# Reworking same-engine synchronisation: removing the extra constant-semaphore waits across the Pool, DVE and PE stages

A Trainium2 kernel in raw Bass, reviewed for correctness before it was run.

## The reference

~~~python
import numpy as np
import jax
import jax.numpy as jnp
def _softmax(x, axis=-1):
    return jax.nn.softmax(x, axis=axis)
def _gelu(x):
    return jax.nn.gelu(x, approximate=True)
def _silu(x):
    return jax.nn.silu(x)
def _sigmoid(x):
    return jax.nn.sigmoid(x)
def _layernorm(x, axis=-1, eps=1e-05):
    m = jnp.mean(x, axis=axis, keepdims=True)
    v = jnp.var(x, axis=axis, keepdims=True)
    return (x - m) / jnp.sqrt(v + eps)
def _scatter_add(tgt, idx, src, axis=0):
    return tgt.at[idx].add(src)
def _segment_sum(src, seg, n):
    return jax.ops.segment_sum(src, seg, n)
kernel_name = 'mk_seq_preln_d1_jaxref_r8_19cc88'
def setup_inputs(seed: int=0):
    np.random.seed(seed)
    _w = jnp.asarray
    def _L0_attn_setup():
        import jax, jax.numpy as jnp
        import numpy as np
        B, T, D = (32, 256, 128)
        key = jax.random.key(seed)
        ks = jax.random.split(key, 5)
        b1 = float(np.sqrt(6.0 / (D + D)))
        b2 = float(np.sqrt(6.0 / (D + 1)))
        return {'x': jax.random.normal(ks[0], (B, T, D), dtype=jnp.float32), 'W1': jax.random.uniform(ks[1], (D, D), minval=-b1, maxval=b1, dtype=jnp.float32), 'b1_': jnp.zeros((D,), dtype=jnp.float32), 'W2': jax.random.uniform(ks[2], (1, D), minval=-b2, maxval=b2, dtype=jnp.float32), 'b2_': jnp.zeros((1,), dtype=jnp.float32)}
    _L0_attn_in = _L0_attn_setup()
    def _L0_ffn_setup():
        import jax, jax.numpy as jnp
        import numpy as np
        B, L, D = (4, 128, 128)
        E, H, K = (16, 64, 8)
        EPS = 1e-12
        def _l2norm(v, axis=-1):
            n = jnp.sqrt(jnp.sum(v * v, axis=axis, keepdims=True))
            return v / jnp.maximum(n, EPS)
        if __name__ == '__main__':
            out = reference(**setup_inputs())
            print(out.shape)
        key = jax.random.key(seed)
        ks = jax.random.split(key, 8)
        s = lambda fan_in: 1.0 / np.sqrt(fan_in)
        return {'x': jax.random.normal(ks[0], (B, L, D), jnp.float32), 'gate_w': jax.random.normal(ks[1], (E, D), jnp.float32) * s(D), 'w_gate': jax.random.normal(ks[2], (E, D, H), jnp.float32) * s(D), 'w_up': jax.random.normal(ks[3], (E, D, H), jnp.float32) * s(D), 'w_down': jax.random.normal(ks[4], (E, H, D), jnp.float32) * s(H), 'sw_gate': jax.random.normal(ks[5], (D, H), jnp.float32) * s(D), 'sw_up': jax.random.normal(ks[6], (D, H), jnp.float32) * s(D), 'sw_down': jax.random.normal(ks[7], (H, D), jnp.float32) * s(H)}
    _L0_ffn_in = _L0_ffn_setup()
    _d = {'L0_attn_x': _L0_attn_in['x'], 'L0_attn_W1': _L0_attn_in['W1'], 'L0_attn_b1_': _L0_attn_in['b1_'], 'L0_attn_W2': _L0_attn_in['W2'], 'L0_attn_b2_': _L0_attn_in['b2_'], 'L0_ffn_gate_w': _L0_ffn_in['gate_w'], 'L0_ffn_w_gate': _L0_ffn_in['w_gate'], 'L0_ffn_w_up': _L0_ffn_in['w_up'], 'L0_ffn_w_down': _L0_ffn_in['w_down'], 'L0_ffn_sw_gate': _L0_ffn_in['sw_gate'], 'L0_ffn_sw_up': _L0_ffn_in['sw_up'], 'L0_ffn_sw_down': _L0_ffn_in['sw_down']}
    _x0 = _d['L0_attn_x']
    _d['L0_attn_x'] = jax.random.normal(jax.random.fold_in(jax.random.key(seed), 1), (4, 1024, 128), dtype=_x0.dtype)
    del _x0
    return _d
def reference(L0_attn_x, L0_attn_W1, L0_attn_b1_, L0_attn_W2, L0_attn_b2_, L0_ffn_gate_w, L0_ffn_w_gate, L0_ffn_w_up, L0_ffn_w_down, L0_ffn_sw_gate, L0_ffn_sw_up, L0_ffn_sw_down):
    def _L0_attn_ref(x, W1, b1_, W2, b2_):
        import jax, jax.numpy as jnp
        import numpy as np
        B, T, D = (32, 256, 128)
        h = jnp.tanh(jnp.einsum('btd,ed->bte', x, W1) + b1_)
        s = jnp.einsum('bte,oe->bto', h, W2) + b2_
        m = jnp.max(s, axis=1, keepdims=True)
        e = jnp.exp(s - m)
        num = jnp.cumsum(e * x, axis=1)
        den = jnp.cumsum(e, axis=1)
        context = num / den
        return context
    def _L0_ffn_ref(x, gate_w, w_gate, w_up, w_down, sw_gate, sw_up, sw_down):
        import jax, jax.numpy as jnp
        import numpy as np
        B, L, D = (4, 128, 128)
        E, H, K = (16, 64, 8)
        EPS = 1e-12
        def _l2norm(v, axis=-1):
            n = jnp.sqrt(jnp.sum(v * v, axis=axis, keepdims=True))
            return v / jnp.maximum(n, EPS)
        if __name__ == '__main__':
            out = reference(**setup_inputs())
            print(out.shape)
        b, l, d = x.shape
        xf = x.reshape(-1, d)
        logits = _l2norm(xf) @ _l2norm(gate_w).T
        scores = jax.nn.sigmoid(logits)
        topk_scores, topk_idx = jax.lax.top_k(scores, K)
        topk_w = topk_scores / jnp.sum(topk_scores, axis=-1, keepdims=True)
        combine = jnp.sum(jax.nn.one_hot(topk_idx, E, dtype=xf.dtype) * topk_w[..., None], axis=1)
        g = jnp.einsum('nd,edh->neh', xf, w_gate)
        u = jnp.einsum('nd,edh->neh', xf, w_up)
        y = jnp.einsum('neh,ehd->ned', jax.nn.silu(g) * u, w_down)
        routed = jnp.einsum('ned,ne->nd', y, combine)
        shared = jax.nn.silu(xf @ sw_gate) * (xf @ sw_up) @ sw_down
        return (routed + shared).reshape(b, l, d)
    x = L0_attn_x
    x = x + _L0_attn_ref(_layernorm(x, axis=-1), L0_attn_W1, L0_attn_b1_, L0_attn_W2, L0_attn_b2_)
    x = x + _L0_ffn_ref(_layernorm(x, axis=-1), L0_ffn_gate_w, L0_ffn_w_gate, L0_ffn_w_up, L0_ffn_w_down, L0_ffn_sw_gate, L0_ffn_sw_up, L0_ffn_sw_down)
    return x
_drawn_inputs = setup_inputs
def setup_inputs(seed=0):
    import zlib
    import numpy as np
    out = dict(_drawn_inputs(seed))
    spreads = {'L0_attn_b1_': (0.0, 0.717)}
    factors = {}
    for name, (base, spread) in spreads.items():
        noise = np.random.default_rng([zlib.crc32(name.encode()), seed]).standard_normal(out[name].shape)
        drawn = base * np.exp(spread * noise) if base else spread * noise
        out[name] = jnp.asarray(drawn.astype(out[name].dtype))
    for name, factor in factors.items():
        out[name] = (out[name] * factor).astype(out[name].dtype)
    return out
~~~

## The kernel before

This version passed the check below.

Parts that the change does not touch are left out, as marked.

~~~python
import concourse.bass as bass
from concourse import mybir
from contextlib import ExitStack
B, T, D = 4, 1024, 128
E, H, K = 16, 64, 8
P = 128
HALF = T // 2
TILES = HALF // P
PAIRS = E // 2
CHUNKS = 1 + PAIRS
STEPS = 2 * CHUNKS
LAG = 2
EPS = 1e-5
NORM_EPS = 1e-12
GU = 2 * H + 2 * E * H
GATE = slice(2 * H, 2 * H + E * H)
UP = slice(2 * H + E * H, GU)
STAGES = {
    0: [("route", 0, 0), ("weigh", 0, 1)],
    1: [("scan", 0, 1), ("collect", -1, 1)],
    2: [("out", -1, 1)],
    3: [("attend", 0, 1), ("stats1", 1, 0)],
# ... lines 23 to 37 left out
FIRST_STAGES = [
    ("small_weights", 0), ("stats1", 0), ("norm1", 0), ("stats1", 1), ("norm1", 1),
    ("spread1", 0), ("hidden", 0), ("score", 0), ("spread1", 1), ("shared_weights", 0), ("hidden", 1),
    ("score", 1), ("softmax", 0), ("gate_weights", 0), ("sums", 0), ("weigh", 0), ("scan", 0), ("denominator", 0),
    ("attend", 0), ("norm2", 0), ("up_weights", 0), ("spread2", 0), ("logits", 0), ("gates", 0), ("down_weights", 0),
]
HEAD = 3
def attention_moe_kernel(nc: bass.Bass, x, w1, b1, w2, b2, gate_w, w_gate, w_up, w_down,
# ... lines 46 to 48 left out
    ALU = mybir.AluOpType
    ACT = mybir.ActivationFunctionType
    AX = mybir.AxisListType
    from concourse import bass_isa
    ctx = ExitStack()
    with ctx:
        def sb(name, shape, dt=f32):
            return ctx.enter_context(nc.sbuf_tensor(name, shape, dt))
        def pb(name):
            return ctx.enter_context(nc.psum_tensor(name, [P, HALF], f32))
        def sem(name):
            return ctx.enter_context(nc.semaphore(name))
        def word(ap):
            return ap.bitcast(f32)
        ident = sb("ident", [P, P])
        upto_sb = sb("upto_sb", [P, P])
        ones = sb("ones", [P, P])
# ... lines 66 to 85 left out
        minus_half = sb("minus_half", [P, TILES])
        zeros = sb("zeros", [P, HALF])
        def pair(name, shape, dt=f32):
            return [sb(f"{name}{h}", shape, dt) for h in range(2)]
        x_in = pair("x_in", [P, TILES, D])
        x_res = pair("x_res", [P, TILES, D])
        xn = pair("xn", [P, TILES, D])
        bn1, bn2 = pair("bn1_", [P, TILES, 6]), pair("bn2_", [P, TILES, 6])
        mv1, mv2 = pair("mv1_", [P, TILES, 2]), pair("mv2_", [P, TILES, 2])
        var_eps1, var_eps2 = pair("var_eps1_", [P, TILES]), pair("var_eps2_", [P, TILES])
        neg_mean1, neg_mean2 = pair("neg_mean1_", [P, TILES]), pair("neg_mean2_", [P, TILES])
        rstd1, rstd2 = pair("rstd1_", [P, TILES]), pair("rstd2_", [P, TILES])
        shift1, shift2 = pair("shift1_", [P, TILES]), pair("shift2_", [P, TILES])
        var512 = pair("var512_", [P, TILES])
        xf_norm = pair("xf_norm", [P, TILES])
        xf_norm2 = pair("xf_norm2_", [P, TILES])
        xf_norm3 = pair("xf_norm3_", [P, TILES])
        half_inv = pair("half_inv", [P, TILES])
        xnt_hi, xnt_lo = sb("xnt_hi", [P, HALF], f32r), sb("xnt_lo", [P, HALF], f32r)
        hid = sb("hid", [P, HALF])
        score_row = pair("score_row", [1, HALF])
        score = sb("score", [P, 2 * TILES])
        top = sb("top", [P, 1])
        top_all = sb("top_all", [P, 1])
        below = sb("below", [P, 2 * TILES])
        weight = sb("weight", [P, 2 * TILES])
        tile_sums = sb("tile_sums", [P, 2 * TILES + 1])
        inv_den = sb("inv_den", [P, 2 * TILES])
        xw = sb("xw", [P, TILES, D])
        num_t = pair("num_t", [P, HALF])
        xf = sb("xf", [P, TILES, D])
        xft_hi, xft_lo = pair("xft_hi", [P, HALF], f32r), pair("xft_lo", [P, HALF], f32r)
        logit_t = sb("logit_t", [E, HALF])
        tanh_half = sb("tanh_half", [P, TILES, E])
        gate = sb("gate", [P, TILES, E])
        best = sb("best", [P, TILES, K])
        struck = sb("struck", [P, TILES, E])
        chosen = sb("chosen", [P, TILES, E])
        best_sum = sb("best_sum", [P, TILES])
# ... lines 125 to 142 left out
        BANK = {}
        for stage, first, second in (
                ("spread1", ps_b, ps_a), ("hidden", ps_b, ps_a), ("score", ps_b, ps_a), ("softmax", ps_a, None),
                ("denominator", ps_b, None), ("scan", ps_a, ps_b), ("attend", ps_a, ps_b), ("spread2", ps_b, ps_a),
                ("logits", ps_a, ps_a), ("gates", ps_a, ps_b), ("route", ps_a, ps_b), ("out", ps_b, ps_a)):
            BANK[stage, 0], BANK[stage, 1] = first, second
        names = """ident_in small_in gwt_in select_in shared_in gate_in up_in down_in
            consts_set w1t_ps w1t_split gw_squared gw_scaled gw_unit_set gwt_ps gwt_split gwt_zeroed
            select_set shared_hi shared_lo gu_hi_set gu_lo_set dn_hi_set dn_lo_set
            stats1_dve stats1_set scale1_pool scale1_set xn_set xnt_ps xnt_hi_set xnt_lo_set
            hid_ps hid_set score_ps score_row_set score_cols_ps score_dve top_set weight_pool
            weight_set sums_set den_ps inv_den_set xw_set xwt_ps num_set num_ps attended
            stats2_dve stats2_set scale2_pool scale2_set half_inv_set xf_set xft_ps xft_hi_set
            xft_lo_set logit_ps logit_set logit_cols_ps tanh_set route_dve comb_set comb_ps
            comb_t_set gate_ready up_ready comb_ready silu_set prod_set hfull_set h_hi_set
            h_lo_set shared_lo_set down_done y_set out_ps result_set""".split()
        s = {n: sem(n) for n in names}
        x_in_loaded = [sem("x_in_loaded0"), sem("x_in_loaded1")]
        x_res_loaded = [sem("x_res_loaded0"), sem("x_res_loaded1")]
        stored = [sem("stored0"), sem("stored1")]
        block = ctx.enter_context(nc.Block())
        def half_no(b, h):
            return 2 * b + h
        def chunk_no(b, h, i):
            return STEPS * b + CHUNKS * h + i
        def wait(eng, name, value):
            if not isinstance(value, int) or value > 0:
                eng.wait_ge(s[name], value)
        def by_itself(eng):
            eng.wait_ge(s["consts_set"], 5)
        def run(step, stages, eng, stages_first=False):
            for name, h in FIRST_STAGES:
                if name in stages:
                    stages[name](0, h)
            def steps(b, first, last, before=True, after=True):
                for n in range(first, last):
                    if not stages_first:
                        step(b, n // CHUNKS, n % CHUNKS)
                    for name, ahead, h in STAGES[n]:
                        if name in stages and (ahead != -1 or before) and (ahead != 1 or after):
                            stages[name](b + ahead, h)
                    if stages_first:
                        step(b, n // CHUNKS, n % CHUNKS)
            steps(0, 0, HEAD, before=False)
            with eng.Fori(0, B - 1) as b:
                steps(b, HEAD, STEPS)
                steps(b + 1, 0, HEAD)
            steps(B - 1, HEAD, STEPS, after=False)
        def tile(t):
            return slice(t * P, (t + 1) * P)
        @block.sync
        def _(sp):
            def rows(src, b, h):
                return src[b, h * HALF:(h + 1) * HALF, :].rearrange("(t p) d -> p t d", p=P)
            sp.dma_start(x_in[0][:], rows(x, 0, 0)).then_inc(x_in_loaded[0], 16)
            sp.dma_start(x_in[1][:], rows(x, 0, 1)).then_inc(x_in_loaded[1], 16)
# ... lines 199 to 213 left out
            with sp.Fori(0, B - 1) as b:
# ... lines 215 to 217 left out
                for h in range(2):
                    store_and_reload(b, h, True)
            for h in range(2):
                store_and_reload(B - 1, h, False)
# ... lines 222 to 224 left out
        def _(act):
            act.dma_start(ident[:], identity).then_inc(s["ident_in"], 16)
            act.dma_start(w1_sb[:], w1).then_inc(s["small_in"], 16)
            act.dma_start(gw_sb[:], gate_w).then_inc(s["gwt_in"], 16)
# ... lines 229 to 256 left out
            def spread1(b, h):
                act.wait_ge(s["xnt_ps"], half_no(b, h) + 1)
                nc.scalar.copy(xnt_hi[:], BANK["spread1", h][:]).then_inc(s["xnt_hi_set"], 1)
            def hidden(b, h):
                act.wait_ge(s["hid_ps"], half_no(b, h) + 1)
                nc.scalar.activation(hid[:], BANK["hidden", h][:], ACT.Tanh, bias=b1_col[:, 0:1]).then_inc(s["hid_set"], 1)
            def weigh(b, h):
                n = half_no(b, h)
# ... lines 265 to 270 left out
            def norm2(b, h):
                n = half_no(b, h)
                act.wait_ge(s["scale2_set"], n + 1)
                wait(act, "xft_ps", n)
                for t in range(TILES):
# ... lines 276 to 278 left out
            def spread2(b, h):
                act.wait_ge(s["xft_ps"], half_no(b, h) + 1)
                nc.scalar.copy(xft_hi[h][:], BANK["spread2", h][:]).then_inc(s["xft_hi_set"], 1)
            def logits(b, h):
                act.wait_ge(s["logit_ps"], half_no(b, h) + 1)
                nc.scalar.copy(logit_t[:], BANK["logits", h][0:E, :]).then_inc(s["logit_set"], 1)
            def gates(b, h):
                n = half_no(b, h)
                act.wait_ge(s["logit_cols_ps"], n + 1)
                act.wait_ge(s["half_inv_set"], n + 1)
                wait(act, "comb_set", n)
                for t in range(TILES):
                    last = nc.scalar.activation(tanh_half[:, t, :], BANK["gates", h][:, t * E:(t + 1) * E],
                                                ACT.Tanh, scale=half_inv[h][:, t:t + 1])
                last.then_inc(s["tanh_set"], 1)
            def route(b, h):
                act.wait_ge(s["comb_ps"], half_no(b, h) + 1)
                nc.scalar.copy(comb_t[h][:], BANK["route", h][0:2 * E, :]).then_inc(s["comb_t_set"], 1)
            def hidden_high(b, h, i):
                if i == 0:
# ... lines 299 to 304 left out
            def before(b, h, i):
                return (b, h, i - 1) if i else ((b, 0, CHUNKS - 1) if h else (b - 1, 1, CHUNKS - 1))
            def step(b, h, i):
                c = chunk_no(b, h, i)
# ... lines 309 to 318 left out
            run(step, {"shared_weights": shared_weights, "gate_weights": gate_weights, "up_weights": up_weights,
                       "down_weights": down_weights, "norm1": norm1, "spread1": spread1, "hidden": hidden,
                       "weigh": weigh, "norm2": norm2, "spread2": spread2, "logits": logits, "gates": gates,
                       "route": route, "collect": collect}, act)
            hidden_high(B - 1, 1, CHUNKS - 1)
            collect(B - 1, 1)
        @block.gpsimd
        def _(pool):
            nc.gpsimd.memset(euler[:], 2.718281828459045).then_inc(s["consts_set"], 1)
            nc.gpsimd.memset(minus_half[:], -0.5).then_inc(s["consts_set"], 1)
            nc.gpsimd.memset(ones[:], 1.0).then_inc(s["consts_set"], 1)
            nc.gpsimd.memset(zeros[:], 0.0).then_inc(s["consts_set"], 1)
            nc.gpsimd.memset(tile_sums[:, 0:1], 0.0).then_inc(s["consts_set"], 1)
            nc.gpsimd.memset(gwt[:], 0.0).then_inc(s["gwt_zeroed"], 1)
            pool.wait_ge(s["consts_set"], 5)
            def small_weights(b, h):
                pool.wait_ge(s["gw_squared"], 2)
                nc.gpsimd.tensor_tensor(gw_inv[:], gw_n2[:], minus_half[0:E, 0:1], ALU.pow).then_inc(s["gw_scaled"], 1)
            def stats1(b, h):
                n = half_no(b, h)
                pool.wait_ge(s["stats1_set"], n + 1)
                nc.gpsimd.tensor_tensor(rstd1[h][:], var_eps1[h][:], minus_half[:], ALU.pow).then_inc(s["scale1_pool"], 1)
                pool.wait_ge(s["scale1_pool"], n + 1)
                nc.gpsimd.tensor_tensor(shift1[h][:], neg_mean1[h][:], rstd1[h][:], ALU.mult).then_inc(s["scale1_set"], 1)
            def softmax(b, h):
                by_itself(pool)
                pool.wait_ge(s["top_set"], b + 1)
                nc.gpsimd.partition_all_reduce(top_all[:], top[:], P, bass_isa.ReduceOp.max).then_inc(s["weight_pool"], 1)
                by_itself(pool)
                pool.wait_ge(s["weight_pool"], 2 * b + 1)
                nc.gpsimd.tensor_scalar(below[:], score[:], top_all[:, 0:1], None, ALU.subtract).then_inc(s["weight_pool"], 1)
                pool.wait_ge(s["weight_pool"], 2 * b + 2)
                wait(pool, "xw_set", 2 * b)
                nc.gpsimd.tensor_tensor(weight[:], euler[:], below[:], ALU.pow).then_inc(s["weight_set"], 1)
            def attend(b, h):
                n = half_no(b, h)
                pool.wait_ge(s["stats2_set"], n + 1)
                nc.gpsimd.tensor_tensor(rstd2[h][:], var_eps2[h][:], minus_half[:], ALU.pow).then_inc(s["scale2_pool"], 1)
                pool.wait_ge(s["scale2_pool"], 4 * n + 1)
                nc.gpsimd.tensor_tensor(shift2[h][:], neg_mean2[h][:], rstd2[h][:], ALU.mult).then_inc(s["scale2_set"], 1)
                nc.gpsimd.tensor_tensor(xf_norm[h][:], var512[h][:], rstd2[h][:], ALU.mult).then_inc(s["scale2_pool"], 1)
                pool.wait_ge(s["scale2_pool"], 4 * n + 2)
                nc.gpsimd.tensor_tensor(xf_norm2[h][:], xf_norm[h][:], rstd2[h][:], ALU.mult).then_inc(s["scale2_pool"], 1)
                by_itself(pool)
                pool.wait_ge(s["scale2_pool"], 4 * n + 3)
                nc.gpsimd.tensor_scalar(xf_norm3[h][:], xf_norm2[h][:], 4 * NORM_EPS ** 2, None, ALU.max).then_inc(s["scale2_pool"], 1)
                pool.wait_ge(s["scale2_pool"], 4 * n + 4)
                nc.gpsimd.tensor_tensor(half_inv[h][:], xf_norm3[h][:], minus_half[:], ALU.pow).then_inc(s["half_inv_set"], 1)
            def hidden_low(b, h, i):
                if i == 0:
                    return
                pool.wait_ge(s["h_hi_set"], chunk_no(b, h, i) + 1)
                nc.gpsimd.tensor_tensor(h_lo[i % 3][:], hfull[(CHUNKS * h + i) % 2][:], word(h_hi[i % 3][:]),
                                        ALU.subtract).then_inc(s["h_lo_set"], 1)
            def step(b, h, i):
                if i:
                    hidden_low(b, h, i - 1)
                elif not (isinstance(b, int) and b == 0 and h == 0):
                    hidden_low(*((b, 0) if h else (b - 1, 1)), CHUNKS - 1)
            run(step, {"small_weights": small_weights, "stats1": stats1, "softmax": softmax, "attend": attend}, pool)
            hidden_low(B - 1, 1, CHUNKS - 1)
        @block.vector
        def _(dve):
            def low(out_, whole, hi, name):
                return nc.vector.tensor_tensor(out_, whole, word(hi), ALU.subtract).then_inc(s[name], 1)
            def small_weights(b, h):
                dve.wait_ge(s["gwt_in"], 16)
                nc.vector.scalar_tensor_tensor(out=gw_sq[:], in0=gw_sb[:], scalar=1.0, in1=gw_sb[:], op0=ALU.mult,
                                               op1=ALU.mult).then_inc(s["gw_squared"], 1)
                dve.wait_ge(s["gw_squared"], 1)
                nc.vector.tensor_reduce(gw_inv[:], gw_sq[:], AX.X, ALU.add).then_inc(s["gw_unit_set"], 1)
                dve.wait_ge(s["gw_unit_set"], 1)
                nc.vector.tensor_scalar(gw_n2[:], gw_inv[:], NORM_EPS ** 2, None, ALU.max).then_inc(s["gw_squared"], 1)
                dve.wait_ge(s["w1t_ps"], 1)
                nc.vector.tensor_copy(w1t[:], ps_a[:, 0:P]).then_inc(s["w1t_split"], 1)
# ... lines 394 to 397 left out
                dve.wait_ge(s["gw_scaled"], 1)
                nc.vector.tensor_scalar(gw_unit[:], gw_sb[:], gw_inv[:, 0:1], None, ALU.mult).then_inc(s["gw_unit_set"], 1)
                dve.wait_ge(s["gwt_zeroed"], 1)
                dve.wait_ge(s["gwt_ps"], 1)
# ... lines 402 to 406 left out
            def shared_weights(b, h):
                dve.wait_ge(s["shared_hi"], 1)
                low(gu_lo[:, 0:2 * H], gu_sb[:, 0:2 * H], gu_hi[:, 0:2 * H], "shared_lo")
            def gate_weights(b, h):
                dve.wait_ge(s["gu_hi_set"], 1)
                low(gu_lo[:, GATE], gu_sb[:, GATE], gu_hi[:, GATE], "gu_lo_set")
            def up_weights(b, h):
                dve.wait_ge(s["gu_hi_set"], 2)
                low(gu_lo[:, UP], gu_sb[:, UP], gu_hi[:, UP], "gu_lo_set")
            def down_weights(b, h):
                dve.wait_ge(s["dn_hi_set"], 1)
                low(dn_lo[:], dn_sb[:], dn_hi[:], "dn_lo_set")
            def moments(src, bn, mv, chain, n):
                for t in range(TILES):
                    last = nc.vector.bn_stats(bn[:, t, :], src[:, t, :])
                last.then_inc(s[chain], 1)
                by_itself(dve)
                dve.wait_ge(s[chain], 2 * n + 1)
                for t in range(TILES):
                    last = nc.vector.bn_aggr(mv[:, t, :], bn[:, t, :])
                last.then_inc(s[chain], 1)
                dve.wait_ge(s[chain], 2 * n + 2)
            def stats1(b, h):
                n = half_no(b, h)
                dve.wait_ge(x_in_loaded[h], 16 * b + 16)
                wait(dve, "xn_set", n - 1)
                moments(x_in[h], bn1[h], mv1[h], "stats1_dve", n)
                nc.vector.tensor_scalar(neg_mean1[h][:], mv1[h][:, :, 0], -1.0, None, ALU.mult)
                nc.vector.tensor_scalar(var_eps1[h][:], mv1[h][:, :, 1], EPS, None, ALU.add).then_inc(s["stats1_set"], 1)
            def spread1(b, h):
                dve.wait_ge(s["xnt_hi_set"], half_no(b, h) + 1)
                low(xnt_lo[:], BANK["spread1", h][:], xnt_hi[:], "xnt_lo_set")
            def score_stage(b, h):
                n = half_no(b, h)
                dve.wait_ge(s["score_ps"], n + 1)
                if h == 0:
                    wait(dve, "score_cols_ps", b)
                nc.vector.tensor_scalar(score_row[h][:], BANK["score", h][0:1, :], b2_sb[0:1, 0:1], None,
                                        ALU.add).then_inc(s["score_row_set"], 1)
            def softmax(b, h):
                dve.wait_ge(s["score_cols_ps"], b + 1)
                wait(dve, "weight_set", b)
                nc.vector.tensor_copy(score[:], BANK["softmax", 0][:, 0:2 * TILES]).then_inc(s["score_dve"], 1)
                dve.wait_ge(s["score_dve"], b + 1)
                nc.vector.tensor_reduce(top[:], score[:], AX.X, ALU.max).then_inc(s["top_set"], 1)
            def sums(b, h):
                dve.wait_ge(s["weight_set"], b + 1)
                nc.vector.tensor_tensor_scan(tile_sums[:, 1:2 * TILES + 1], weight[:], zeros[:, 0:2 * TILES],
                                             0.0, ALU.add, ALU.add).then_inc(s["sums_set"], 1)
            def denominator(b, h):
                dve.wait_ge(s["den_ps"], b + 1)
                nc.vector.reciprocal(inv_den[:], BANK["denominator", 0][:, 0:2 * TILES]).then_inc(s["inv_den_set"], 1)
            def scan(b, h):
                n = half_no(b, h)
# ... lines 461 to 464 left out
                start = num_t[0][:, HALF - 1:HALF] if h else 0.0
                nc.vector.tensor_tensor_scan(num_t[h][:], zeros[:], BANK["scan", h][:], start, ALU.add,
                                             ALU.add).then_inc(s["num_set"], 1)
            def attend(b, h):
                n = half_no(b, h)
# ... lines 470 to 472 left out
                for t in range(TILES):
                    col = h * TILES + t
                    last = nc.vector.scalar_tensor_tensor(
                        out=x_res[h][:, t, :], in0=BANK["attend", h][:, tile(t)], scalar=inv_den[:, col:col + 1],
                        in1=x_res[h][:, t, :], op0=ALU.mult, op1=ALU.add)
                last.then_inc(s["attended"], 1)
                dve.wait_ge(s["attended"], n + 1)
                moments(x_res[h], bn2[h], mv2[h], "stats2_dve", n)
                nc.vector.tensor_scalar(neg_mean2[h][:], mv2[h][:, :, 0], -1.0, None, ALU.mult)
                nc.vector.tensor_scalar(var512[h][:], mv2[h][:, :, 1], 4.0 * D, None, ALU.mult)
                nc.vector.tensor_scalar(var_eps2[h][:], mv2[h][:, :, 1], EPS, None, ALU.add).then_inc(s["stats2_set"], 1)
            def spread2(b, h):
                dve.wait_ge(s["xft_hi_set"], half_no(b, h) + 1)
                low(xft_lo[h][:], BANK["spread2", h][:], xft_hi[h][:], "xft_lo_set")
            def gates(b, h):
                n = half_no(b, h)
                chain = [0]
                def link(ins):
                    ins.then_inc(s["route_dve"], 1)
                    chain[0] += 1
                    by_itself(dve)
                    dve.wait_ge(s["route_dve"], 7 * n + chain[0])
                dve.wait_ge(s["tanh_set"], n + 1)
                link(nc.vector.tensor_scalar(gate[:], tanh_half[:], 0.5, 0.5, ALU.mult, ALU.add))
                for t in range(TILES):
                    last = nc.vector.max(best[:, t, :], gate[:, t, :])
                link(last)
                for t in range(TILES):
                    last = nc.vector.match_replace(struck[:, t, :], best[:, t, :], gate[:, t, :], -1.0)
                link(last)
                nc.vector.scalar_tensor_tensor(out=chosen[:], in0=struck[:], scalar=0.0, in1=gate[:],
                                               op0=ALU.is_lt, op1=ALU.mult)
                link(nc.vector.tensor_reduce(best_sum[:], best[:], AX.X, ALU.add))
                link(nc.vector.reciprocal(inv_best[:], best_sum[:]))
                link(nc.vector.tensor_tensor(comb[:], chosen[:], inv_best[:].unsqueeze(2).broadcast_to([P, TILES, E]),
                                             ALU.mult))
                wait(dve, "comb_ps", n)
                link(nc.vector.tensor_copy(comb_hl[:, :, 0:E], comb[:]))
                nc.vector.tensor_tensor(comb_hl[:, :, E:2 * E], comb[:], word(comb_hl[:, :, 0:E]),
                                        ALU.subtract).then_inc(s["comb_set"], 1)
            def step(b, h, i):
                c = chunk_no(b, h, i)
# ... lines 515 to 517 left out
                if i == 0:
                    wait(dve, "h_lo_set", PAIRS * n - 1)
                    nc.vector.tensor_tensor(hfull[buf][0:H, :], silu[buf][0:H, :], ps_gate[buf][H:P, :],
                                            ALU.mult).then_inc(s["prod_set"], 1)
                    return
                dve.wait_ge(s["up_ready"], PAIRS * n + i)
                nc.vector.tensor_tensor(prod[buf][:], silu[buf][:], ps_up[buf][:], ALU.mult).then_inc(s["prod_set"], 1)
                dve.wait_ge(s["comb_ready"], PAIRS * n + i)
                dve.wait_ge(s["prod_set"], c + 1)
# ... lines 527 to 530 left out
                else:
                    dve.wait_ge(s["h_lo_set"], PAIRS * n + i - 2)
                nc.vector.tensor_tensor(hfull[buf][:], prod[buf][:], ps_comb[:], ALU.mult).then_inc(s["hfull_set"], 1)
                if i == 1:
                    dve.wait_ge(s["h_hi_set"], chunk_no(b, h, 1))
                    low(h_shared[H:P, :], hfull[1 - buf][0:H, :], h_shared[0:H, :], "shared_lo_set")
            def out_stage(b, h):
                dve.wait_ge(s["out_ps"], half_no(b, h) + 1)
                dve.wait_ge(stored[h], 16 * b + 16)
                nc.vector.tensor_tensor(result[h][:].rearrange("p t d -> p (t d)"), BANK["out", h][:],
                                        x_res[h][:].rearrange("p t d -> p (t d)"), ALU.add).then_inc(s["result_set"], 1)
            for h in range(2):
                nc.vector.memset(result[h][:, 0, 0:1], 0.0).then_inc(stored[h], 16)
            run(step, {"small_weights": small_weights, "shared_weights": shared_weights,
                       "gate_weights": gate_weights, "up_weights": up_weights, "down_weights": down_weights,
                       "stats1": stats1, "spread1": spread1, "score": score_stage, "softmax": softmax, "sums": sums,
                       "denominator": denominator, "scan": scan, "attend": attend, "spread2": spread2,
                       "gates": gates, "out": out_stage}, dve)
            out_stage(B - 1, 1)
        @block.tensor
        def _(pe):
            mm = nc.tensor.matmul
            def split_product(out_, w_hi, w_lo, m_hi, m_lo, start=True, stop=True):
                mm(out_, w_hi, m_lo, start=start, stop=False)
                mm(out_, w_lo, m_hi, start=False, stop=False)
                return mm(out_, w_hi, m_hi, start=False, stop=stop)
            def transposes(out_, src):
                for t in range(TILES):
                    last = nc.tensor.transpose(out_[:, tile(t)], src(t), ident[:])
                return last
            def is_int(b, value):
                return isinstance(b, int) and b == value
            def small_weights(b, h):
                pe.wait_ge(s["ident_in"], 16)
                pe.wait_ge(s["small_in"], 16 * 5)
                nc.tensor.transpose(ps_a[:, 0:P], w1_sb[:], ident[:]).then_inc(s["w1t_ps"], 1)
                pe.wait_ge(s["gw_unit_set"], 2)
                nc.tensor.transpose(ps_b[:, 0:E], gw_unit[:], ident[0:E, 0:E]).then_inc(s["gwt_ps"], 1)
            def spread1(b, h):
                pe.wait_ge(s["xn_set"], half_no(b, h) + 1)
                if is_int(b, 0):
                    pe.wait_ge(s["w1t_split" if h else "gwt_split"], 1)
                elif h:
                    pe.wait_ge(s["logit_set"], 2 * b)
                transposes(BANK["spread1", h], lambda t: xn[h][:, t, :]).then_inc(s["xnt_ps"], 1)
            def hidden(b, h):
                pe.wait_ge(s["xnt_lo_set"], half_no(b, h) + 1)
                if is_int(b, 0) and h == 0:
                    pe.wait_ge(s["w1t_split"], 3)
                split_product(BANK["hidden", h][:], w1t_hi[:], w1t_lo[:], xnt_hi[:],
                              xnt_lo[:]).then_inc(s["hid_ps"], 1)
            def score_stage(b, h):
                pe.wait_ge(s["hid_set"], half_no(b, h) + 1)
                mm(BANK["score", h][0:1, :], w2_col[:], hid[:], start=True, stop=True).then_inc(s["score_ps"], 1)
            def softmax(b, h):
                by_itself(pe)
                pe.wait_ge(s["score_row_set"], 2 * b + 2)
                for t in range(2 * TILES):
                    last = nc.tensor.transpose(BANK["softmax", 0][:, t:t + 1], score_row[t // TILES][:, tile(t % TILES)],
                                               ident[0:1, 0:1])
                last.then_inc(s["score_cols_ps"], 1)
            def scan(b, h):
                pe.wait_ge(s["xw_set"], half_no(b, h) + 1)
                transposes(BANK["scan", h], lambda t: xw[:, t, :]).then_inc(s["xwt_ps"], 1)
            def denominator(b, h):
                pe.wait_ge(s["sums_set"], b + 1)
                if not is_int(b, 0):
                    pe.wait_ge(s["result_set"], 2 * b - 1)
                den = BANK["denominator", 0][:, 0:2 * TILES]
                mm(den, ones[:], tile_sums[:, 0:2 * TILES], start=True, stop=False)
                mm(den, upto_sb[:], weight[:], start=False, stop=True).then_inc(s["den_ps"], 1)
            def attend(b, h):
                pe.wait_ge(s["num_set"], half_no(b, h) + 1)
                transposes(BANK["attend", h], lambda t: num_t[h][:, tile(t)]).then_inc(s["num_ps"], 1)
            def spread2(b, h):
                pe.wait_ge(s["xf_set"], half_no(b, h) + 1)
                transposes(BANK["spread2", h], lambda t: xf[:, t, :]).then_inc(s["xft_ps"], 1)
            def logits(b, h):
                pe.wait_ge(s["xft_lo_set"], half_no(b, h) + 1)
                if is_int(b, 0) and h == 0:
                    pe.wait_ge(s["gwt_split"], 3)
                split_product(BANK["logits", h][:], gwt_hi[:], gwt_lo[:], xft_hi[h][:],
                              xft_lo[h][:]).then_inc(s["logit_ps"], 1)
            def gates(b, h):
                pe.wait_ge(s["logit_set"], half_no(b, h) + 1)
                if h and not is_int(b, B - 1):
                    by_itself(pe)
                    pe.wait_ge(s["score_row_set"], 2 * b + 3)
                for t in range(TILES):
                    last = nc.tensor.transpose(BANK["gates", h][:, t * E:(t + 1) * E], logit_t[:, tile(t)],
                                               ident[0:E, 0:E])
                last.then_inc(s["logit_cols_ps"], 1)
            def route(b, h):
                pe.wait_ge(s["comb_set"], half_no(b, h) + 1)
                for t in range(TILES):
                    last = nc.tensor.transpose(BANK["route", h][0:2 * E, tile(t)], word(comb_hl[:, t, :]), ident[:])
                last.then_inc(s["comb_ps"], 1)
            def out_stage(b, h):
                pe.wait_ge(s["y_set"], half_no(b, h) + 1)
                transposes(BANK["out", h], lambda t: y_t[:, tile(t)]).then_inc(s["out_ps"], 1)
            def down(b, h, i):
                n = half_no(b, h)
                cols = slice(i * D, (i + 1) * D)
                pe.wait_ge(s["h_hi_set"], chunk_no(b, h, i) + 1)
                if i == 0:
                    pe.wait_ge(s["shared_lo_set"], n + 1)
                    wait(pe, "y_set", n)
                    if is_int(b, 0) and h == 0:
                        pe.wait_ge(s["dn_lo_set"], 1)
                    mm(ps_y[:], dn_lo[:, cols], h_shared[:], start=True, stop=False)
                    last = mm(ps_y[:], dn_hi[:, cols], h_shared[:], start=False, stop=False)
                else:
                    pe.wait_ge(s["h_lo_set"], PAIRS * n + i)
# ... lines 644 to 646 left out
            def step(b, h, i):
# ... lines 648 to 658 left out
                def from_x(bank, first):
                    cols = slice(first, first + P)
                    return split_product(bank[:], gu_hi[:, cols], gu_lo[:, cols], xft_hi[h][:], xft_lo[h][:])
                if i == 0:
                    from_x(ps_gate[buf], 0).then_inc(s["gate_ready"], 1)
                else:
# ... lines 665 to 668 left out
                    wait(pe, "hfull_set", PAIRS * n + i - 1)
                    mm(ps_comb[:], select[:, (i - 1) * P:i * P], comb_t[h][:], start=True,
                       stop=True).then_inc(s["comb_ready"], 1)
                if i >= LAG:
                    down(b, h, i - LAG)
                elif h:
                    down(b, 0, CHUNKS + i - LAG)
                elif not is_int(b, 0):
                    down(b - 1, 1, CHUNKS + i - LAG)
            run(step, {"small_weights": small_weights, "spread1": spread1, "hidden": hidden, "score": score_stage,
                       "softmax": softmax, "scan": scan, "denominator": denominator, "attend": attend,
                       "spread2": spread2, "logits": logits, "gates": gates, "route": route, "out": out_stage},
                pe, stages_first=True)
            for i in range(CHUNKS - LAG, CHUNKS):
                down(B - 1, 1, i)
            out_stage(B - 1, 1)
_INS = ["L0_attn_x", "L0_attn_W1", "L0_attn_b1_", "L0_attn_W2", "L0_attn_b2_", "L0_ffn_gate_w", "L0_ffn_w_gate",
        "L0_ffn_w_up", "L0_ffn_w_down", "L0_ffn_sw_gate", "L0_ffn_sw_up", "L0_ffn_sw_down"]
def kernel(**inputs):
# ... lines 688 to 692 left out
    arrays["pair_select"] = np.tile(np.kron(np.eye(E, dtype=np.float32), np.ones((1, H), np.float32)), (2, 1))
    arrays["upto"] = np.triu(np.ones((P, P), np.float32))
    nc = bacc.Bacc("TRN2", target_bir_lowering=False, num_devices=1)
    args = [nc.dram_tensor(name, a.shape, mybir.dt.from_np(a.dtype), kind="ExternalInput").ap()
            for name, a in arrays.items()]
    result = nc.dram_tensor("out_dram", (B, T, D), mybir.dt.float32, kind="ExternalOutput").ap()
# ... lines 699 to 702 left out
~~~

## The change

The change removes the `by_itself` helper, which put an already satisfied wait on `consts_set` in front of certain real waits, so Pool, DVE and PE issue fewer instructions per half. DVE now uses `dve.drain()` between dependent steps of the moments and the expert selection, with fewer increments on those chain semaphores. On Pool and PE, a plain instruction carries the real wait: a copy into `top_own`, a broadcast `tensor_tensor` for `below`, the moved `shift2`, and an ordinary identity matmul as the first of each group of small transposes. The values computed are meant to stay the same.

~~~diff
--- before.py
+++ after.py
@@ -105,8 +105,9 @@
         hid = sb("hid", [P, HALF])
         score_row = pair("score_row", [1, HALF])
         score = sb("score", [P, 2 * TILES])
         top = sb("top", [P, 1])
+        top_own = sb("top_own", [P, 1])
         top_all = sb("top_all", [P, 1])
         below = sb("below", [P, 2 * TILES])
         weight = sb("weight", [P, 2 * TILES])
         tile_sums = sb("tile_sums", [P, 2 * TILES + 1])
@@ -167,10 +168,8 @@
             return STEPS * b + CHUNKS * h + i
         def wait(eng, name, value):
             if not isinstance(value, int) or value > 0:
                 eng.wait_ge(s[name], value)
-        def by_itself(eng):
-            eng.wait_ge(s["consts_set"], 5)
         def run(step, stages, eng, stages_first=False):
             for name, h in FIRST_STAGES:
                 if name in stages:
                     stages[name](0, h)
@@ -340,28 +339,27 @@
                 nc.gpsimd.tensor_tensor(rstd1[h][:], var_eps1[h][:], minus_half[:], ALU.pow).then_inc(s["scale1_pool"], 1)
                 pool.wait_ge(s["scale1_pool"], n + 1)
                 nc.gpsimd.tensor_tensor(shift1[h][:], neg_mean1[h][:], rstd1[h][:], ALU.mult).then_inc(s["scale1_set"], 1)
             def softmax(b, h):
-                by_itself(pool)
                 pool.wait_ge(s["top_set"], b + 1)
-                nc.gpsimd.partition_all_reduce(top_all[:], top[:], P, bass_isa.ReduceOp.max).then_inc(s["weight_pool"], 1)
-                by_itself(pool)
+                nc.gpsimd.tensor_tensor(top_own[:], top[:], zeros[:, 0:1], ALU.add)
+                nc.gpsimd.partition_all_reduce(top_all[:], top_own[:], P, bass_isa.ReduceOp.max).then_inc(s["weight_pool"], 1)
                 pool.wait_ge(s["weight_pool"], 2 * b + 1)
-                nc.gpsimd.tensor_scalar(below[:], score[:], top_all[:, 0:1], None, ALU.subtract).then_inc(s["weight_pool"], 1)
+                nc.gpsimd.tensor_tensor(below[:], score[:], top_all[:].broadcast_to([P, 2 * TILES]),
+                                        ALU.subtract).then_inc(s["weight_pool"], 1)
                 pool.wait_ge(s["weight_pool"], 2 * b + 2)
                 wait(pool, "xw_set", 2 * b)
                 nc.gpsimd.tensor_tensor(weight[:], euler[:], below[:], ALU.pow).then_inc(s["weight_set"], 1)
             def attend(b, h):
                 n = half_no(b, h)
                 pool.wait_ge(s["stats2_set"], n + 1)
                 nc.gpsimd.tensor_tensor(rstd2[h][:], var_eps2[h][:], minus_half[:], ALU.pow).then_inc(s["scale2_pool"], 1)
                 pool.wait_ge(s["scale2_pool"], 4 * n + 1)
-                nc.gpsimd.tensor_tensor(shift2[h][:], neg_mean2[h][:], rstd2[h][:], ALU.mult).then_inc(s["scale2_set"], 1)
                 nc.gpsimd.tensor_tensor(xf_norm[h][:], var512[h][:], rstd2[h][:], ALU.mult).then_inc(s["scale2_pool"], 1)
                 pool.wait_ge(s["scale2_pool"], 4 * n + 2)
                 nc.gpsimd.tensor_tensor(xf_norm2[h][:], xf_norm[h][:], rstd2[h][:], ALU.mult).then_inc(s["scale2_pool"], 1)
-                by_itself(pool)
                 pool.wait_ge(s["scale2_pool"], 4 * n + 3)
+                nc.gpsimd.tensor_tensor(shift2[h][:], neg_mean2[h][:], rstd2[h][:], ALU.mult).then_inc(s["scale2_set"], 1)
                 nc.gpsimd.tensor_scalar(xf_norm3[h][:], xf_norm2[h][:], 4 * NORM_EPS ** 2, None, ALU.max).then_inc(s["scale2_pool"], 1)
                 pool.wait_ge(s["scale2_pool"], 4 * n + 4)
                 nc.gpsimd.tensor_tensor(half_inv[h][:], xf_norm3[h][:], minus_half[:], ALU.pow).then_inc(s["half_inv_set"], 1)
             def hidden_low(b, h, i):
@@ -418,15 +416,13 @@
                 low(dn_lo[:], dn_sb[:], dn_hi[:], "dn_lo_set")
             def moments(src, bn, mv, chain, n):
                 for t in range(TILES):
                     last = nc.vector.bn_stats(bn[:, t, :], src[:, t, :])
-                last.then_inc(s[chain], 1)
-                by_itself(dve)
-                dve.wait_ge(s[chain], 2 * n + 1)
+                dve.drain()
                 for t in range(TILES):
                     last = nc.vector.bn_aggr(mv[:, t, :], bn[:, t, :])
                 last.then_inc(s[chain], 1)
-                dve.wait_ge(s[chain], 2 * n + 2)
+                dve.wait_ge(s[chain], n + 1)
             def stats1(b, h):
                 n = half_no(b, h)
                 dve.wait_ge(x_in_loaded[h], 16 * b + 16)
                 wait(dve, "xn_set", n - 1)
@@ -489,15 +485,15 @@
                 chain = [0]
                 def link(ins):
                     ins.then_inc(s["route_dve"], 1)
                     chain[0] += 1
-                    by_itself(dve)
-                    dve.wait_ge(s["route_dve"], 7 * n + chain[0])
+                    dve.wait_ge(s["route_dve"], 5 * n + chain[0])
                 dve.wait_ge(s["tanh_set"], n + 1)
-                link(nc.vector.tensor_scalar(gate[:], tanh_half[:], 0.5, 0.5, ALU.mult, ALU.add))
-                for t in range(TILES):
-                    last = nc.vector.max(best[:, t, :], gate[:, t, :])
-                link(last)
+                nc.vector.tensor_scalar(gate[:], tanh_half[:], 0.5, 0.5, ALU.mult, ALU.add)
+                dve.drain()
+                for t in range(TILES):
+                    nc.vector.max(best[:, t, :], gate[:, t, :])
+                dve.drain()
                 for t in range(TILES):
                     last = nc.vector.match_replace(struck[:, t, :], best[:, t, :], gate[:, t, :], -1.0)
                 link(last)
                 nc.vector.scalar_tensor_tensor(out=chosen[:], in0=struck[:], scalar=0.0, in1=gate[:],
@@ -557,8 +553,12 @@
             def transposes(out_, src):
                 for t in range(TILES):
                     last = nc.tensor.transpose(out_[:, tile(t)], src(t), ident[:])
                 return last
+            def turn(t, out_, src, eye):
+                if t == 0:
+                    return mm(out_, src, eye, start=True, stop=True)
+                return nc.tensor.transpose(out_, src, eye)
             def is_int(b, value):
                 return isinstance(b, int) and b == value
             def small_weights(b, h):
                 pe.wait_ge(s["ident_in"], 16)
@@ -582,13 +582,12 @@
             def score_stage(b, h):
                 pe.wait_ge(s["hid_set"], half_no(b, h) + 1)
                 mm(BANK["score", h][0:1, :], w2_col[:], hid[:], start=True, stop=True).then_inc(s["score_ps"], 1)
             def softmax(b, h):
-                by_itself(pe)
                 pe.wait_ge(s["score_row_set"], 2 * b + 2)
                 for t in range(2 * TILES):
-                    last = nc.tensor.transpose(BANK["softmax", 0][:, t:t + 1], score_row[t // TILES][:, tile(t % TILES)],
-                                               ident[0:1, 0:1])
+                    last = turn(t, BANK["softmax", 0][:, t:t + 1], score_row[t // TILES][:, tile(t % TILES)],
+                                ident[0:1, 0:1])
                 last.then_inc(s["score_cols_ps"], 1)
             def scan(b, h):
                 pe.wait_ge(s["xw_set"], half_no(b, h) + 1)
                 transposes(BANK["scan", h], lambda t: xw[:, t, :]).then_inc(s["xwt_ps"], 1)
@@ -613,13 +612,11 @@
                               xft_lo[h][:]).then_inc(s["logit_ps"], 1)
             def gates(b, h):
                 pe.wait_ge(s["logit_set"], half_no(b, h) + 1)
                 if h and not is_int(b, B - 1):
-                    by_itself(pe)
                     pe.wait_ge(s["score_row_set"], 2 * b + 3)
                 for t in range(TILES):
-                    last = nc.tensor.transpose(BANK["gates", h][:, t * E:(t + 1) * E], logit_t[:, tile(t)],
-                                               ident[0:E, 0:E])
+                    last = turn(t, BANK["gates", h][:, t * E:(t + 1) * E], logit_t[:, tile(t)], ident[0:E, 0:E])
                 last.then_inc(s["logit_cols_ps"], 1)
             def route(b, h):
                 pe.wait_ge(s["comb_set"], half_no(b, h) + 1)
                 for t in range(TILES):
~~~

## The check

The check is the build for the chip, then a run in the instruction-level simulator with its race detector on. The run must end, and the outputs must be finite and agree with the reference within bounds. The ways it can end:

A. it passes
B. a data race: two accesses to the same memory (SBUF, PSUM or DRAM) that nothing orders, a PSUM bank conflict among them
C. a semaphore race: a wait that different increments can meet, or an increment or clear that is not ordered with a wait and can change what the wait sees
D. deadlock or hang: instructions wait on each other for ever, whether the build finds the cycle, the simulator stops, or the run times out
E. NaN or inf turns up in an output or on the way
F. wrong values: finite, but they differ from the reference by more than the check allows
G. a read of memory that was never written or still holds another tile's data, or an access out of bounds
H. the build refuses the kernel: no space, an operand or instruction that the hardware rules do not allow, or a check of the builder such as low-precision accumulation
I. the chip stops the program with an error

## The review, before the run

**Pool softmax, the highest risk.** DVE writes `top` and increments `top_set`, and Pool waits `b + 1`. Two dependent instructions then follow with nothing between them:
- `nc.gpsimd.tensor_tensor(top_own[:], top[:], zeros[:, 0:1], ALU.add)` has no `then_inc`.
- `nc.gpsimd.partition_all_reduce(top_all[:], top_own[:], P, ...)` reads all 128 partitions of `top_own`.

The Trainium skill's GPSIMD Engine Reference says consecutive Pool instructions are not a barrier between the eight cores. A Pool instruction that reads partitions written by another core just before needs a wait on the producer's semaphore. A cross-partition reduction is the sort of reader this rule concerns.

Every other visible read-after-write on Pool in this kernel has such a wait: `consts_set` for the constants, `scale1_pool`, `scale2_pool` at `4n+1` to `4n+4`, and `weight_pool` at `2b+1` and `2b+2`. The old code reduced `top` directly, and that read was ordered by `top_set`. The new pair has neither a semaphore nor a drain, and it repeats for every b. It could be safe only if the reduction waits for the engine internally or the detector treats Pool as strictly serial. No visible line shows either.

**Other softmax accesses.**
- `below` waits `weight_pool >= 2b+1`, and the two increments per b are unchanged.
- `top_all[:].broadcast_to([P, 2 * TILES])` has the right shape.
- Reuse of `top` is ordered: DVE waits `weight_set >= b` before the next softmax.
- Reuse of `top_own` is ordered by Pool's own `weight_pool` wait.

**Loss of the `consts_set` waits.** These waits also ordered DVE and PE after Pool's memsets of `zeros`, `ones` and `tile_sums[:, 0:1]`.
- Pool still runs `pool.wait_ge(s["consts_set"], 5)` before any later increment.
- DVE `sums` waits `weight_set`, and PE `denominator` waits `sums_set`. The order therefore survives transitively.

**DVE moments.**
- `dve.drain()` stands between `bn_stats` and `bn_aggr`, so `bn` is complete when it is read.
- The chain semaphore now gets one increment per half, and `n + 1` matches for n = 0..7.

**DVE gates.**
- Five `link` calls remain: `match_replace`, the reduce, the reciprocal, `comb`, and the copy into `comb_hl`. `5 * n + chain[0]` is exact.
- Drains separate `gate` from `max` and `max` from `match_replace`.
- `chosen` is read two linked instructions later, as before.

**Pool attend.**
- `scale2_pool` still gets four increments per half: `rstd2`, `xf_norm`, `xf_norm2`, `xf_norm3`.
- `shift2` now carries the `4n+3` wait. `xf_norm3` follows it in program order, so `xf_norm2` is complete.
- `shift2` needs only `rstd2`, ready at `4n+1`. `scale2_set` still increments once per half. Raising it later creates no cycle, because none of Pool's waits in between depends on ACT.
- DVE's reuse of `var512` and `neg_mean2` still follows `half_inv_set`, ACT gates and `tanh_set`.

**PE `turn`.**
- `mm(out_, src, eye)` computes `src.T @ eye`. The shapes are [1,128] with [1,1] giving [128,1], and [16,128] with [16,16] giving [128,16].
- The start flag clears only written-bits, not data. It comes first in the group, so nothing already written in that bank is accumulated onto.
- All operands are fp32, as in the existing `score` and `den` matmuls. Multiplying by the identity should not disturb the values.
- The waits on `score_row_set` and `logit_set` are unchanged.

**Space and numerics.** One more [P, 1] tile is negligible. Adding zero to the maximum changes nothing that matters. Even a simulator that executes the unsynchronised pair in order would compute the right values, so detection of the race is the likely failure rather than wrong numbers.

**Least trusted place:** `top_own` written and then read by `partition_all_reduce` with no wait.

Chances: A 0.30, B 0.57, C 0.02, D 0.02, E 0.01, F 0.02, G 0.01, H 0.04, I 0.01.

Forecast: B.

## The result

The version failed with a data race.

~~~text
RaceCondition: Single-core race (core 0)
READ(top_own) without proper synchronization with prior op WRITE(top_own) which is Pool instruction #17, but this READ is only synchronized with Pool instructions through #16.
Prior Instruction I-576 :  PL TensorTensor wait:S[top_set]>=1 out=[dt.float32@top_own_set:[[1, 128], [1, 1]]] in=[dt.float32@top_set:[[1, 128], [1, 1]], dt.float32@zeros_set:[[512, 128], [1, 1]]] op=AluOpType.add 
Current Instruction I-577 :  PL PartitionAllReduce out=[dt.float32@top_all_set:[[1, 128], [1, 1]]] in=[dt.float32@top_own_set:[[1, 128], [1, 1]]] isa_opcode=240 verify=True op_name=PartitionAllReduce _channels=128 _reduce_op=ReduceOp.max  update:S[weight_pool]++1
~~~

## The repair

A later version passed the same check. Against the failing version:

~~~diff
--- before.py
+++ after.py
@@ -100,19 +100,19 @@
         xf_norm = pair("xf_norm", [P, TILES])
         xf_norm2 = pair("xf_norm2_", [P, TILES])
         xf_norm3 = pair("xf_norm3_", [P, TILES])
         half_inv = pair("half_inv", [P, TILES])
         xnt_hi, xnt_lo = sb("xnt_hi", [P, HALF], f32r), sb("xnt_lo", [P, HALF], f32r)
         hid = sb("hid", [P, HALF])
         score_row = pair("score_row", [1, HALF])
         score = sb("score", [P, 2 * TILES])
         top = sb("top", [P, 1])
-        top_own = sb("top_own", [P, 1])
+        own_score = sb("own_score", [P, 2 * TILES])
         top_all = sb("top_all", [P, 1])
         below = sb("below", [P, 2 * TILES])
         weight = sb("weight", [P, 2 * TILES])
         tile_sums = sb("tile_sums", [P, 2 * TILES + 1])
         inv_den = sb("inv_den", [P, 2 * TILES])
         xw = sb("xw", [P, TILES, D])
         num_t = pair("num_t", [P, HALF])
         xf = sb("xf", [P, TILES, D])
         xft_hi, xft_lo = pair("xft_hi", [P, HALF], f32r), pair("xft_lo", [P, HALF], f32r)
@@ -335,22 +335,22 @@
                 nc.gpsimd.tensor_tensor(gw_inv[:], gw_n2[:], minus_half[0:E, 0:1], ALU.pow).then_inc(s["gw_scaled"], 1)
             def stats1(b, h):
                 n = half_no(b, h)
                 pool.wait_ge(s["stats1_set"], n + 1)
                 nc.gpsimd.tensor_tensor(rstd1[h][:], var_eps1[h][:], minus_half[:], ALU.pow).then_inc(s["scale1_pool"], 1)
                 pool.wait_ge(s["scale1_pool"], n + 1)
                 nc.gpsimd.tensor_tensor(shift1[h][:], neg_mean1[h][:], rstd1[h][:], ALU.mult).then_inc(s["scale1_set"], 1)
             def softmax(b, h):
                 pool.wait_ge(s["top_set"], b + 1)
-                nc.gpsimd.tensor_tensor(top_own[:], top[:], zeros[:, 0:1], ALU.add)
-                nc.gpsimd.partition_all_reduce(top_all[:], top_own[:], P, bass_isa.ReduceOp.max).then_inc(s["weight_pool"], 1)
+                nc.gpsimd.tensor_tensor(own_score[:], score[:], zeros[:, 0:2 * TILES], ALU.add)
+                nc.gpsimd.partition_all_reduce(top_all[:], top[:], P, bass_isa.ReduceOp.max).then_inc(s["weight_pool"], 1)
                 pool.wait_ge(s["weight_pool"], 2 * b + 1)
-                nc.gpsimd.tensor_tensor(below[:], score[:], top_all[:].broadcast_to([P, 2 * TILES]),
+                nc.gpsimd.tensor_tensor(below[:], own_score[:], top_all[:].broadcast_to([P, 2 * TILES]),
                                         ALU.subtract).then_inc(s["weight_pool"], 1)
                 pool.wait_ge(s["weight_pool"], 2 * b + 2)
                 wait(pool, "xw_set", 2 * b)
                 nc.gpsimd.tensor_tensor(weight[:], euler[:], below[:], ALU.pow).then_inc(s["weight_set"], 1)
             def attend(b, h):
                 n = half_no(b, h)
                 pool.wait_ge(s["stats2_set"], n + 1)
                 nc.gpsimd.tensor_tensor(rstd2[h][:], var_eps2[h][:], minus_half[:], ALU.pow).then_inc(s["scale2_pool"], 1)
                 pool.wait_ge(s["scale2_pool"], 4 * n + 1)
~~~

## Why

**The fault.** Two adjacent lines in Pool's `softmax` cause it:

- `nc.gpsimd.tensor_tensor(top_own[:], top[:], zeros[:, 0:1], ALU.add)` writes `top_own` and has no `then_inc`.
- `nc.gpsimd.partition_all_reduce(top_all[:], top_own[:], P, bass_isa.ReduceOp.max)` reads `top_own`, and no wait or drain stands between the two.

The version before the change had no such dependency. Its reduction read `top`, which DVE writes and announces with `top_set`. The change put a Pool write between that announcement and the reduction.

**How the message arises.** The call is the first one, with b = 0, made from `FIRST_STAGES`. `pool.wait_ge(s["top_set"], b + 1)` then waits for 1, and the tool shows that wait on the TensorTensor: `wait:S[top_set]>=1`. The PartitionAllReduce is printed with no wait, only `update:S[weight_pool]++1`.

The write is Pool instruction #17, and the read is known to follow Pool instructions only "through #16". Being next in Pool's program order therefore does not count as ordering. The wait on `top_set` orders DVE's write of `top`, and says nothing about Pool's own write of `top_own`.

**What the repair does.** The decisive line is `partition_all_reduce(top_all[:], top[:], ...)`. The reduction reads DVE's `top` again, and Pool passes the `top_set` wait before it reaches the reduction. The read-after-write between the two adjacent instructions is gone, so this is a cure and not a silenced report.

The preceding Pool instruction stays, but now copies `score` into `own_score`, which the reduction does not read. `score` is safe to read there. DVE waits on `score_dve` after copying into it, and only then runs the reduce that raises `top_set`.

The new buffer has its own reader, `below`. Between writer and reader come the reduction, which raises `weight_pool`, and `pool.wait_ge(s["weight_pool"], 2 * b + 1)`. The copy itself raises nothing, so this relies on the completion of a later Pool instruction covering an earlier one. The check accepted that.

**What has nothing to do with it.** The repair diff leaves alone the DVE drains, the counts `n + 1` and `5 * n + chain[0]`, the moved `shift2`, `turn`, and the removal of `by_itself`. The passing version contains all of them.

The moved `shift2` is a useful contrast. It also carries a wait (`4 * n + 3`) for the instruction behind it. That instruction, `xf_norm3`, reads `xf_norm2`, which was produced before the wait and not by `shift2`.

**Another repair.** Giving the `top_own` write an increment on a semaphore of its own and waiting for it before the reduction would supply the missing order. This is not run.

**Not settled.** The tool reports one pair, on the first call. The same two lines serve every b, but no later trip was shown to be reported. Whether the failing version would have given right values was also not shown.

## On a chip

It may do harm on a chip: the Trainium skill's GPSIMD Engine Reference states, as measured on trn2, that a Pool instruction reading partitions which a different core wrote in the preceding Pool instruction can read stale bytes. The reduction takes the maximum over all 128 partitions, so it could use old contents of `top_own`. Whether the reduction's own implementation synchronises the cores first is not shown, and neither is how far a stale maximum would move the output.

## The review in hindsight

The review named the cause and chose the right letter. The deciding step was to ask, for the new buffer `top_own`, who writes it, who reads it and what stands between: "The new pair has neither a semaphore nor a drain". It then compared the pair with the other dependent pairs in Pool's stages, naming their waits on `scale1_pool`, `scale2_pool` and `weight_pool`. It also noted that the old reduction read `top`, which `top_set` covered.

It left 0.30 on passing, in case the detector treated Pool as strictly serial or the reduction waited internally. The first doubt had evidence against it in the code: those same-engine Pool waits in a version that passed suggest that program order is not taken as enough, though they do not prove it.

Its clearances of the drains, the counts of five links and one chain increment, the moved `shift2` and `turn` are borne out by the later version, which passed with all of them in place.

## What to carry to other kernels

When an instruction is placed ahead of another so that it carries a wait, check that the second does not read what the first writes; the wait covers the earlier producer and not the carrier's own output. For every new intermediate buffer, name its writer, its reader and what orders the two, even when both are adjacent on one engine. On Pool this matters most before a cross-partition read, since the GPSIMD Engine Reference says consecutive instructions are no barrier between the cores.
